# A change to a kernel

A Trainium2 kernel in raw Bass. Each change is traced through the code before it is run; then its result is given, and at the end why.

## The inputs

From the reference program:

~~~python
kernel_name = 'mk_adaln_ffn_d2_seqx_r8_1b1389'
~~~

The reference program's inputs, by name, type and shape:

~~~text
x: float32 [64, 32, 512]
itok_B_8_3872: int32 [64]
itok_B_3_7: int32 [64]
L0_cond_log_dt: float32 [32]
L0_cond_C: float32 [32, 64, 2]
L0_cond_log_A_real: float32 [32, 64]
L0_cond_A_imag: float32 [32, 64]
L0_cond_D: float32 [32]
L0_ffn_W_gate: float32 [1376, 512]
L0_ffn_W_up: float32 [1376, 512]
L0_ffn_W_down: float32 [512, 1376]
L1_cond_weight: float32 [8, 512, 512]
L1_ffn_route_w: float32 [8, 512]
L1_ffn_A: float32 [8, 16, 512]
L1_ffn_Bw: float32 [8, 512, 16]
~~~

## The kernel

This version passes the check below. Parts that the changes do not touch are left out, as marked.

~~~python
from contextlib import ExitStack
import concourse.bass as bass
from concourse import mybir
ALU = mybir.AluOpType
ACT = mybir.ActivationFunctionType
F32 = mybir.dt.float32
F32R = mybir.dt.float32r
I32 = mybir.dt.int32
AX_X = mybir.AxisListType.X
P = 128
B, H, L = 64, 32, 512
N_STATE = 64
D_FF = 1376
E, R = 8, 16
C = L // P
F = -(-D_FF // P)
ER = E * R
Z = E + ER
NA = 16
NB = L // NA
TOK = B * H
TILE = 512
NT = TOK // TILE
ND = NT // 2
BT = TILE // H
BD = 2 * BT
G = TILE // P
HALF = TILE // 2
GB = P // H
PAIRS = H // 2
KROW = P + L
QUARTER = 8
Y_FREE = 4
K_ID, K_A, K_E, K_B, K_L, K_SIGN, K_OFF, K_RANK, K_END = 0, 128, 144, 160, 192, 196, 197, 198, 206
# ... lines 35 to 41 stand in the diff
TWO_PI = 6.283185
W_A11, W_A12, W_A22, W_S1, W_S2, W_S3, W_S4 = range(7)
Y_B11, Y_B21, Y_B22, Y_T1, Y_T2, Y_T3, Y_T4 = range(7)
Y_ORDER = (Y_B11, Y_T1, Y_T2, Y_B21, Y_T3, Y_T4, Y_B22)
PART_A, PART_C, PART_B, PART_D = 1, 2, 3, 4
PARTS = 4
DOWN = ([("sum", "B11", "A11", g) for g in range(3)] + [("rest", "B21", "A12", g) for g in range(2)]
        + [("sum", "T2", "S2", g) for g in range(3)] + [("rest", "B21", "A12", 2)] + [("sum", "T3", "S3", g) for g in range(3)]
        + [("rest", "L11", "A11", None), ("sum", "L11", "A21", None)] + [("sum", "T4", "A22", g) for g in range(3)]
        + [("odd", "T1", "S1", g) for g in range(3)] + [("odd", "L12", "A21", None), ("odd", "L12", "S3", None)]
        + [("odd", "B22", "S4", g) for g in range(3)])
DOWN_PAIRS = {0: (1, 2), 1: (0, 3), 2: (4,), None: (5,)}
DOWN_H = list(dict.fromkeys((h, g) for _, h, _, g in DOWN))
DOWN_T = [("T1", 0), ("T3", 0), ("T1", 1), ("T1", 2), ("T2", 0), ("T2", 1), ("T4", 0), ("T2", 2), ("T3", 1),
          ("T3", 2), ("T4", 1), ("T4", 2)]
# ... lines 57 to 63 stand in the diff
        def sb(name, shape, dt, off=None):
            size = 4
            for n in shape[1:]:
                size *= n
            if off is None:
                off, at[0] = at[0], at[0] + -(-size // 32) * 32
            return nc.alloc_sbuf_tensor_at(name, shape, dt, offset=off)
        def region(size):
            off, at[0] = at[0], at[0] + size
            return off
        def sem(name):
            return ctx.enter_context(nc.semaphore(name))
        def ps(name):
            return ctx.enter_context(nc.psum_tensor(name, [P, 512], F32))
        MBYTES = GB * C * Z * 4
        AWBYTES = C * Z * 4
        r_y, r_uy, r_h = region(57344), region(H * 1024 + 512), region(14 * 2048)
        r_whi, r_wlo = region(14336), region(14336)
        r_st, r_sum = region(8192), region(8192)
        r_t, r_x = region(7 * 2048), region(8192)
        r_mb, r_wht = region(MBYTES), region(5120)
        y_hi = sb("y_hi", [P, 7, 2, TILE], F32R, r_y)
        y_lo = sb("y_lo", [P, 7, 2, TILE], F32R, r_y + 28672)
        uy = sb("uy", [P, ND, H, C, BD], F32, r_uy)
        h_a = sb("h_a", [P, 8, TILE], F32, r_uy)
        h_b = sb("h_b", [P, 14, TILE], F32, r_h)
        w_hi = sb("w_hi", [P, 2, 7, 2 * P], F32R, r_whi)
        w_lo = sb("w_lo", [P, 2, 7, 2 * P], F32R, r_wlo)
        stage = sb("stage", [P, 2, 2, C * P], F32, r_st)
        sums = sb("sums", [P, 2, 4, 2 * P], F32, r_sum)
        t_quarter = sb("t_quarter", [P, 4, 2, QUARTER * BT], F32, r_h + 8192)
        t_half = sb("t_half", [P, 4, 2, 2 * QUARTER * BT], F32, r_sum)
        p1_sb, base_sb0, base_sb1, both_sb = (sb(n, [P, TILE], F32, r_t + 2048 * i)
                                              for i, n in enumerate(("p1_sb", "base_sb0", "base_sb1", "both_sb")))
        gate_e, gate_o, up_o = (sb(n, [P, TILE], F32, r_t + 2048 * (4 + i)) for i, n in enumerate(("gate_e", "gate_o", "up_o")))
        base_sb = [base_sb0, base_sb1]
        hs_hi = [sb("hs_hi0", [P, TILE], F32R, r_whi + 7168), sb("hs_hi1", [P, TILE], F32R, r_whi + 11264)]
        hs_lo = [sb("hs_lo0", [P, TILE], F32R, r_whi + 9216), sb("hs_lo1", [P, TILE], F32R, r_wlo + 11264)]
        r_ds = region(4096)
        ds = [sb("ds0", [P, 2, L], F32R, r_ds), sb("ds1", [P, 2, L], F32R, r_wlo + 7168),
              sb("ds2", [P, 2, L], F32R, r_st), sb("ds3", [P, 2, L], F32R, r_st + 4096)]
        wd_raw = sb("wd_raw", [P, 2, L], F32, r_x)
        wd_pair = sb("wd_pair", [P, 2, L], F32R, r_x + 4096)
        ws_raw = sb("ws_raw", [P, 4, 2, 2 * P], F32, r_mb)
        ws = sb("ws", [P, 4, 2, 2 * P], F32R, r_mb)
        dh_hi = [sb(f"dh_hi{i}", [P, 2, TILE], F32R, o) for i, o in enumerate((r_sum, r_whi + 7168, r_whi))]
        dh_lo = [sb(f"dh_lo{i}", [P, 2, TILE], F32R, o) for i, o in enumerate((r_sum + 4096, r_wlo + 7168, r_wlo))]
        t2 = [sb("t2_0", [P, 2, TILE], F32, r_t + 8704), sb("t2_1", [P, 2, TILE], F32, r_y + 53248)]
        dw = [sb(f"dw{i}", [P, 2, 2 * P], F32R, o) for i, o in enumerate((r_ds, r_ds + 2048, r_st, r_st + 2048, r_st + 4096, r_st + 6144,
                                                                        r_whi + 11264, r_wlo + 11264))]
        x1 = [sb("x1_0", [P, C, TILE], F32, r_x), sb("x1_1", [P, C, TILE], F32, r_uy + 16384)]
        out_half = sb("out_half", [P, 4, 2, HALF], F32, r_uy + 57344)
        mb0 = sb("mb0", [P, GB, C, Z], F32, r_mb)
        mb1 = sb("mb1", [P, GB, C, Z], F32, r_t)
        mb2 = sb("mb2", [P, GB, C, Z], F32, r_uy + 24576)
        mby = [sb(f"mby{i}", [P, GB, C, Z], F32, r_y + i * MBYTES) for i in range(6)]
        wht_hi = sb("wht_hi", [P, TILE], F32R, r_wht)
# ... lines 121 to 127 stand in the diff
        best = sb("best", [P, 2, E], F32)
        cand = sb("cand", [P, 2, E], F32)
        first = sb("first", [P, 2, 1], F32)
        chosen = sb("chosen", [P, 2, E], F32)
        rw = sb("rw", [P, 2, E], F32)
        dk_sb = sb("dk_sb", [1, H], F32)
        assert at[0] <= nc.sbuf_top, (at[0], nc.sbuf_top)
        we_sb = [sb(f"we_sb{i}", [P, C, C, P], F32, r_h + 8192 * i) for i in range(3)]
        we_sb.append(sb("we_sb3", [P, C, C, P], F32, r_st))
        we_a = sb("we_a", [P, C // 2, C, P], F32, r_whi + 7168)
# ... lines 138 to 144 stand in the diff
        phase = sb("phase", [P, 2048], F32, r_y)
        whole = sb("whole", [P, 2048], F32, r_y + 8192)
        expo = sb("expo", [P, H, NA + NB], F32, r_y + 16384)
        u_tab = sb("u_tab", [P, H, NA], F32, r_y + 22528)
        v_tab = sb("v_tab", [P, H, NB], F32, r_y + 24576)
        q_tab = sb("q_tab", [P, H, NA], F32, r_y + 28672)
        par = sb("par", [P, 5, H], F32, r_y + 30720)
        small = sb("small", [P, 40, H], F32, r_y + 31360)
        len_sb = sb("len_sb", [P, B], I32, r_y + 36480)
        id_sb = sb("id_sb", [1, B], I32, r_y + 36736)
        idle_sb = sb("idle_sb", [P, P], F32, r_y + 36992)
        zero = sb("zero", [H, P], F32, r_y + 37504)
        id_neg = small[0:1, 36:38, :].rearrange("p a h -> p (a h)")
        id_fit = small[0:1, 38:40, :].rearrange("p a h -> p (a h)")
        ident = con[:, K_ID:K_ID + P]
        bk = [ps(f"bk{i}") for i in range(8)]
        sum_ps, rest_ps, odd_ps = [bk[0], bk[1]], bk[2], [bk[3], bk[4]]
        s_ps, z_ps = bk[6], bk[7]
        conv_ps = [bk[0], bk[1], bk[3], bk[4]]
        aw_ps = [[bk[2], bk[5]], [bk[6], bk[7]]]
        k_ps = conv_ps[0:2]
        down_even, down_odd = [bk[5], bk[1], bk[4], bk[2]], [bk[0], bk[3], bk[5], bk[1]]
        down_ps = {"sum": (bk[5], bk[1]), "rest": (bk[4], bk[2]), "odd": (bk[0], bk[3])}
        end_z = [bk[2], bk[4]]
        k_dram = nc.dram_tensor("k_dram", [H, KROW], F32)
# ... lines 170 to 179 stand in the diff
        ut_in = sem("ut_in")
        toep_in = [sem(f"toep_in{i}") for i in range(4)]
        stage_in = [sem(f"stage_in{i}") for i in range(2)]
        wd_in = [sem(f"wd_in{i}") for i in range(2)]
        x1_in = [sem(f"x1_in{i}") for i in range(2)]
        mb0_in, mb1_in, mb2_in = sem("mb0_in"), sem("mb1_in"), sem("mb2_in")
        ds_out, ds_in = sem("ds_out"), [sem(f"ds_in{i}") for i in range(4)]
        mby_in = [sem(f"mby_in{i}") for i in range(6)]
        out_done, last_out = sem("out_done"), sem("last_out")
        k_out, aw_out, aw_out_late = sem("k_out"), [sem(f"aw_out{i}") for i in range(4)], sem("aw_out_late")
        s_step = sem("s_step")
        s4d, s4d_em, sin_done, exp_done = sem("s4d"), sem("s4d_em"), sem("sin_done"), sem("exp_done")
        s4d_at = {}
        u_done, v_done = sem("u_done"), sem("v_done")
        k_done, k_ready, mask_done, ids_done = sem("k_done"), sem("k_ready"), sem("mask_done"), sem("ids_done")
        aw_done, aw_copied = sem("aw_done"), sem("aw_copied")
        conv_done, y_done = sem("conv_done"), sem("y_done")
        t_done, yhi_done, ylo_done = sem("t_done"), sem("yhi_done"), sem("ylo_done")
        sums_done, whi_done, wlo_done = sem("sums_done"), sem("whi_done"), sem("wlo_done")
        p1_done, p2_done, p3_done, p4_done = sem("p1_done"), sem("p2_done"), sem("p3_done"), sem("p4_done")
        p5_done, p6_done, p7_done = sem("p5_done"), sem("p6_done"), sem("p7_done")
        p1_copied, base_copied, both_copied = sem("p1_copied"), sem("base_copied"), sem("both_copied")
        gate_e_done, gate_o_done, up_o_done = sem("gate_e_done"), sem("gate_o_done"), sem("up_o_done")
        silu_e_done, silu_o_done = sem("silu_e_done"), sem("silu_o_done")
        h_e_done, h_o_done = sem("h_e_done"), sem("h_o_done")
        hshi_done, hslo_done, wdhi_done, wdlo_done = sem("hshi_done"), sem("hslo_done"), sem("wdhi_done"), sem("wdlo_done")
        step_done, chunk_done = sem("step_done"), sem("chunk_done")
        ws_step, ws_sums, ws_hi, ws_lo, ws_out = sem("ws_step"), sem("ws_sums"), sem("ws_hi"), sem("ws_lo"), sem("ws_out")
        dw_in = [sem(f"dw_in{i}") for i in range(SLOTS)]
        dt_done, dhhi_done, dhlo_done, down_done, down_added = (sem("dt_done"), sem("dhhi_done"), sem("dhlo_done"), sem("down_done"),
                                                                sem("down_added"))
        x1_done = sem("x1_done")
        z_done, wh_done, wht_ps, wht_done = sem("z_done"), sem("wh_done"), sem("wht_ps"), sem("wht_done")
        whtlo_done, b2hi_done, b2lo_done = sem("whtlo_done"), sem("b2hi_done"), sem("b2lo_done")
        o_done, out_ready, route = sem("o_done"), sem("out_ready"), sem("route")
        end_x1, end_zs, end_wh, end_wht_ps = sem("end_x1"), sem("end_zs"), sem("end_wh"), sem("end_wht_ps")
        end_wht, end_whtlo, end_o, end_out = sem("end_wht"), sem("end_whtlo"), sem("end_o"), sem("end_out")
        def over(i, n):
            return small[:, i, :].unsqueeze(2).to_broadcast([P, H, n])
        def index(k, n):
            return con[:, k:k + n].unsqueeze(1).to_broadcast([P, H, n])
        def tab(t, at_, n):
            return t[:, at_:at_ + H * n].rearrange("p (h n) -> p h n", n=n)
# ... lines 223 to 261 left out
                return h_b[:, i:i + 1, :]
            i = {"B11": 0, "T1": 0, "B12": 1, "T3": 1, "B21": 2, "T4": 2, "B22": 3}[block]
            if g == 2:
                return h_b[:, 8 + i:9 + i, :]
            return [h_a, h_b][g][:, 0:8, :].rearrange("p (n k) t -> p n k t", k=4)[:, :, i, :]
        def h_made(eng, odd, second, g):
            f = F - 1 if g is None else 2 * max(DOWN_PAIRS[g]) + second
            eng.wait_ge(h_o_done if odd else h_e_done, F + f + 1)
        def t_count(block, g):
            return DOWN_T.index((block, g)) + 1
        def lo_count(block, g):
            return DOWN_H.index((block, g)) + 1
        def left_h(eng, j):
            eng.wait_ge(down_done, 2 * (j + (j >= 12) + (j >= 19)) + 2)
        def ds_at(m):
            d, j = divmod(m, 2 * F)
            return j % 4, 16 * (d * (6 if j % 4 < 2 else 5) + j // 4 + 1)
        END_X1 = [(0, slice(0, BT)), (1, slice(0, BT // 2)), (1, slice(BT // 2, BT))]
        END_CHUNKS = (2, 3, 0, 1)
        END_DVE = [("route", 0, 0), ("route", 1, 0), ("wht", 0, 0), ("wht", 1, 0),
                   ("out", 0, 0), ("out", 0, 1), ("out", 1, 0), ("out", 1, 1)]
        END_PE = [("z", 0, 0), ("z", 1, 0), ("z", 0, 1), ("z", 1, 1), ("wht", 0, 0), ("warm", 0, 0), ("wht", 1, 0),
                  ("out", 0, 0), ("out", 0, 1), ("out", 1, 0), ("out", 1, 1)]
        def end_bank(a, k):
            return down_ps[("sum", "odd")[a]][k]
        def group_mb(t, g):
            if t == 0:
                return [mb0, mb1][g % 2], [mb0_in, mb1_in][g % 2], 64 * (g // 2 + 1)
            if t == 1:
                return [mb0, mb2][g % 2], [mb0_in, mb2_in][g % 2], 64 * (g // 2 + [3, 1][g % 2])
            if t == 2 and g == 0:
                return mb0, mb0_in, 64 * 5
            if t == 3 and g == 3:
                return mb1, mb1_in, 64 * 3
            i = g - 1 if t == 2 else g + 3
            return mby[i], mby_in[i], 64
        block = ctx.enter_context(nc.Block())
# ... lines 299 to 309 stand in the diff
            def load_we(e):
                if e >= 4:
                    sp.wait_ge(aw_done, e - 3)
                sp.dma_start(we_sb[WE_SLOT[e]][:, :, :, :], we[e]).then_inc(we_in[e], 16)
            def load_u(q):
                if q:
                    sp.wait_ge(ut_in, 16 * q)
                heads = slice(8 * q, 8 * q + 8)
                sp.dma_start(uy[:, :, heads, :, :], ut[:, :, heads]).then_inc(ut_in, 16)
            load_we(2)
            load_we(3)
            sp.dma_start(dk_sb[:, :], d_skip).then_inc(rows_in, 16)
            sp.dma_start(len_sb[:, :], lens).then_inc(rows_in, 16)
            sp.dma_start(id_sb[:, :], ids).then_inc(rows_in, 16)
            load_we(4)
            load_we(5)
            def load_w(d, f):
                if d == 0 and f < 2:
                    sp.wait_ge(aw_done, 4)
                elif f < 2:
                    left_step(sp, 2 * F - 4 + f)
                else:
                    sp.wait_ge(wlo_done, part_count(d, f - 2, PART_B))
                    sp.wait_ge(sums_done, d * F + f - 1)
                sp.dma_start(stage[:, f % 2, :, :].rearrange("p g k -> p (g k)"), wgu[f]).then_inc(stage_in[f % 2], 16)
            load_we(6)
            load_u(0)
            load_w(0, 0)
            load_w(0, 1)
            sp.dma_start(we_a[:, :, :, :], we[E - 1][:, 0:C // 2]).then_inc(we_a_in, 16)
            sp.wait_ge(k_ready, 2)
            sp.dma_start(k_dram[:, 0:P], zero[:, :]).then_inc(k_out, 16)
            sp.dma_start(k_dram[:, P:KROW].rearrange("h (a b) -> a h b", a=NA), k_sb[:, :, :]).then_inc(k_out, 16)
            sp.wait_ge(k_out, 32)
            def load_toep(pair):
                if pair >= 4:
                    sp.wait_ge(conv_done, pair - 3)
                sp.dma_start(toep[:, pair % 4, :, :],
                             bass.AP(k_dram, pair * 2 * KROW + 1, [[1, P], [KROW, 2], [1, L]])).then_inc(toep_in[pair % 4], 16)
            def load_wd(f):
# ... lines 350 to 352 left out
                sp.dma_start(wd_raw[:, f % 2, :], wd[f]).then_inc(wd_in[f % 2], 16)
# ... lines 354 to 395 left out
            def load_x(t):
                sp.dma_start(x1[t % 2][:, :, :], xt[t * C:(t + 1) * C].rearrange("c p d -> p c d")).then_inc(x1_in[t % 2], 16)
# ... lines 398 to 405 left out
            sp.dma_start(we_sb[0][:, C // 2:C, :, :], we[E - 1][:, C // 2:C]).then_inc(we_in[E - 1], 16)
# ... lines 407 to 410 left out
            sp.dma_start(b2_raw[:, :], b2).then_inc(b2_in, 16)
# ... lines 412 to 416 left out
            sp.wait_ge(aw_copied, E)
            sp.dma_start(aw_dram[:, 4 * C * Z:E * C * Z], aw_sb[:, :, :, :].rearrange("p e c z -> p (e c z)")).then_inc(aw_out_late, 16)
# ... lines 419 to 455 left out
            last = NT * C - C
            for i in range(4):
                a, k = divmod(i, 2)
                sp.wait_ge(end_out, i + 1)
                sp.dma_start(out[last + 2 * k:last + 2 * k + 2, :, a * HALF:(a + 1) * HALF].rearrange("c p d -> p c d"),
# ... lines 461 to 463 left out
        def dve_pick(dve, n, bank):
            logits = bank[:, :].rearrange("p (i k) -> p i k", i=2)[:, :, 0:E]
            dve.tensor_reduce(mx[:, :, :], logits, AX_X, ALU.max).then_inc(route, 1)
            dve.wait_ge(route, n * 6 + 1)
            dve.tensor_tensor(best[:, :, :], logits, mx[:, :, :].to_broadcast([P, 2, E]), ALU.is_ge).then_inc(route, 1)
            dve.wait_ge(route, n * 6 + 2)
            dve.tensor_tensor(cand[:, :, :], best[:, :, :], con[:, K_RANK:K_RANK + E].unsqueeze(1).to_broadcast([P, 2, E]),
# ... lines 471 to 474 left out
            dve.tensor_tensor(chosen[:, :, :], cand[:, :, :], first[:, :, :].to_broadcast([P, 2, E]), ALU.is_equal).then_inc(route, 1)
            dve.wait_ge(route, n * 6 + 5)
            dve.tensor_tensor(rw[:, :, :], chosen[:, :, :], mx[:, :, :].to_broadcast([P, 2, E]), ALU.mult).then_inc(route, 1)
            dve.wait_ge(route, n * 6 + 6)
        def dve_weigh(dve, bank):
            prods = bank[:, :].rearrange("p (i k) -> p i k", i=2)[:, :, E:Z].rearrange("p i (e r) -> p i e r", e=E)
            return dve.tensor_tensor(wh[:, :, :].rearrange("p i (e r) -> p i e r", e=E), prods,
                                     rw[:, :, :].unsqueeze(3).to_broadcast([P, 2, E, R]), ALU.mult)
# ... lines 483 to 595 left out
        def dve_end(dve, step, a, k):
# ... lines 597 to 608 left out
            if step == "out":
                dve.wait_ge(end_o, 2 * a + k + 1)
                rows, sums_ = (v.rearrange("p (c h b) -> p c h b", c=2, h=H) for v in
                               (out_half[:, 2 * a + k, :, :].rearrange("p c t -> p (c t)"), end_bank(a, k)[:, :]))
                x = x1[1][:, ds, :].rearrange("p c (h b) -> p c h b", b=BT)[:, :, :, seq]
                dve.tensor_tensor(rows, sums_, x, ALU.add).then_inc(end_out, 1)
# ... lines 615 to 667 left out
        def dve_gate_up(dve, d):
            for f in range(F + 1):
# ... lines 670 to 706 left out
                if d == 0 and f == 2:
                    dve.wait_ge(b2hi_done, 1)
                    dve.tensor_tensor(b2_lo[:, :], b2_raw[:, :], b2_hi[:, :].bitcast(F32), ALU.subtract).then_inc(b2lo_done, 1)
# ... lines 710 to 759 left out
        def dve_s4d(dve):
# ... lines 761 to 802 left out
            dve.wait_ge(par_in, 16)
# ... lines 804 to 810 left out
            s4d_at["exponent"] = count[s4d]
            def side():
                yield from exp_parts(s4d_em, al, S(21), S(22), S(23), S(24), S(25))
                tt(s4d_em, S(24), S(24), S(25), ALU.mult)
                yield
                ts(s4d_em, S(25), S(25), -1.0, None, ALU.add)
                yield
                tt(s4d_em, S(24), S(24), S(25), ALU.add)
                yield
                stt(s4d_em, S(28), ar, 0.5, ar, ALU.mult, ALU.mult, wait=False)
                stt(s4d_em, S(29), ai, 0.5, ai, ALU.mult, ALU.mult, wait=False)
                yield
                tt(s4d_em, S(28), S(28), S(29), ALU.add)
                yield
                seen(s4d_em)
                step(s4d_em, dve.reciprocal(S(28), S(28)))
                step(s4d_em, dve.tensor_scalar(par[:, 4:5, :], par[:, 4:5, :], con[:, K_SIGN:K_SIGN + 1], None, ALU.mult))
                yield
            em_steps = side()
            def em_step():
                next(em_steps, None)
            ts(s4d, S(10), wi, INV_2PI, None, ALU.mult)
            em_step()
            ts(s4d, S(11), S(10), ROUND, ROUND, ALU.add, ALU.subtract)
            em_step()
            tt(s4d, S(16), S(10), S(11), ALU.subtract)
            em_step()
            ts(s4d, S(12), S(16), 0.25, ROUND, ALU.add, ALU.add)
            em_step()
            ts(s4d, S(12), S(12), ROUND, -0.25, ALU.subtract, ALU.add)
            em_step()
            tt(s4d, S(17), S(16), S(12), ALU.subtract)
            s4d_at["angle"] = count[s4d]
            em_step()
            ts(s4d, S(10), S(16), float(NB), None, ALU.mult)
            em_step()
            ts(s4d, S(11), S(10), ROUND, ROUND, ALU.add, ALU.subtract)
# ... lines 848 to 854 stand in the diff
            em_step()
            ts(s4d, phase[:, 512:1024], phase[:, 0:512], 0.25, None, ALU.add)
            em_step()
            ts(s4d, phase[:, 1024:2048], phase[:, 1024:2048], con[:, K_OFF:K_OFF + 1], None, ALU.add)
            em_step()
            ts(s4d, whole[:, :], phase[:, :], ROUND, ROUND, ALU.add, ALU.subtract)
            em_step()
            tt(s4d, phase[:, :], phase[:, :], whole[:, :], ALU.subtract)
            s4d_at["turns"] = count[s4d]
            for _ in em_steps:
                pass
            seen(s4d_em)
            em, pair = S(24), "p a h -> p (a h)"
            dve.wait_ge(sin_done, 2)
            siny, cosy, sinh = S(18), S(19), S(20)
            tt(s4d, S(26), em, cosy, ALU.mult, wait=False)
            tt(s4d, S(30), sinh, sinh, ALU.mult, wait=False)
            stt(s4d, S(27), em, 1.0, siny, ALU.add, ALU.mult, wait=False)
            stt(s4d, S(26), S(30), -2.0, S(26), ALU.mult, ALU.add)
            def twice(i, w=1):
                return (small[:, i, :] if isinstance(i, int) else i).unsqueeze(1).to_broadcast([P, 2, H])
            tt(s4d, S(30, 2), S(26, 2), twice(5), ALU.mult)
            tt(s4d, S(32, 2), S(26, 2), twice(par[:, 2, :]), ALU.mult, wait=False)
            tt(s4d, S(34), S(33), S(30), ALU.subtract)
            tt(s4d, S(35), S(31), S(32), ALU.add, wait=False)
            tt(s4d, S(34, 2), S(34, 2), twice(28), ALU.mult)
            tt(s4d, S(30, 2), S(34, 2), twice(par[:, 3, :]), ALU.mult)
            tt(s4d, S(32, 2), S(34, 2), twice(par[:, 4, :]), ALU.mult, wait=False)
            tt(s4d, S(26), S(30), S(33), ALU.add)
            tt(s4d, S(27), S(31), S(32), ALU.subtract, wait=False)
            dve.wait_ge(sin_done, 3)
            tt(s4d, u_tab[:, :, :], tab(phase, 512, NA), over(26, NA), ALU.mult)
            tt(s4d, q_tab[:, :, :], tab(phase, 0, NA), over(27, NA), ALU.mult, wait=False)
            tt(s4d, u_tab[:, :, :], u_tab[:, :, :], q_tab[:, :, :], ALU.add)
            dve.wait_ge(exp_done, H)
            seen(s4d)
# ... lines 891 to 893 left out
        def _(dve):
# ... lines 895 to 897 left out
            for i in range(C):
                last = dve.tensor_scalar(mask[:, :, i, :], len_sb[:, :].rearrange("p (d b) -> p d b", d=ND),
                                         con[:, K_L + i:K_L + i + 1], None, ALU.is_gt)
            last.then_inc(mask_done, 1)
            dve.tensor_scalar(id_neg, id_sb[:, :], 0.0, float(E), ALU.is_lt, ALU.mult).then_inc(mask_done, 1)
# ... lines 903 to 905 left out
            dve.tensor_scalar(id_row[:, :], id_fit, 0.0, float(E - 1), ALU.max, ALU.min).then_inc(ids_done, 1)
            dve.memset(zero[:, :], 0.0).then_inc(k_ready, 1)
            dve.wait_ge(k_done, 1)
            dve.tensor_copy(k_sb[:, 0:H // 2, :].rearrange("a h b -> a (h b)"), k_ps[0][0:NA, :]).then_inc(k_copied, 1)
# ... lines 910 to 913 left out
            for pair in range(PAIRS):
                q, s = divmod(pair, 4)
                dve.wait_ge(conv_done, pair + 1)
                for k in range(2):
                    last = dve.tensor_tensor(uy[:, :, 2 * pair + k, :, :].rearrange("p d c b -> p d (c b)"),
                                             conv_ps[s][:, k * C * B:(k + 1) * C * B].rearrange("p (d x) -> p d x", d=ND),
                                             mask[:, :, :, :].rearrange("p d c b -> p d (c b)"), ALU.mult)
                last.then_inc(y_done, 1)
# ... lines 922 to 1010 left out
        def act_gate_up(act, d):
            for f in range(F + 1):
# ... lines 1013 to 1043 left out
                if n == 0:
                    copy_aw(act, E - 1)
# ... lines 1046 to 1048 left out
                if d == 0 and f == 2:
                    act.wait_ge(b2_in, 16)
                    act.activation(b2_hi[:, :], b2_raw[:, :], ACT.Copy).then_inc(b2hi_done, 1)
                if d == 0 and f < F:
                    act_split_wd(act, f)
                    if f % 2 or f == F - 1:
                        act_split_ws(act, f // 2)
                if d and f == F - 1:
                    act_down_hi(act, 1)
                if f >= 1:
                    act.wait_ge(gate_o_done, n)
                    act.activation(gate_o[:, :], gate_o[:, :], ACT.Silu).then_inc(silu_o_done, 1)
                if f == F - 1 and d == 0:
                    act_split_step(act, 0)
        def act_down(act, t):
            for f in range(2 if t % 2 == 0 else 0, F):
                act_split_step(act, t * F + f)
                if t == 0:
                    for i in range((f - 2) * 10 // 9, (f - 1) * 10 // 9):
                        act_split_y(act, 1, i // 7, i % 7)
                if t == 1 and f < 4:
                    act_split_y(act, 1, 1, f + 3)
                if t == 1 and f == 10:
                    act_wht(act, 0)
            if t == 1:
                for part in (PART_A, PART_C, PART_B, PART_D):
                    act_split_w(act, 1, 0, part)
        def copy_aw(act, e):
            act.wait_ge(aw_done, e + 1)
            if e >= 4:
                act.wait_ge(aw_out[e % 4], 16)
            for k in range(2):
                last = act.activation(aw_sb[:, e % 4, 2 * k:2 * k + 2, :].rearrange("p c z -> p (c z)"),
                                      aw_ps[e % 2][k][:, 0:2 * Z], ACT.Copy)
            last.then_inc(aw_copied, 1)
        @block.scalar
        def _(act):
            act.wait_ge(zeros_done, 1)
            act.activation(mx[:, 0, :], idle_sb[:, 0:1], ACT.Exp)
            def exps(first, end):
# ... lines 1089 to 1095 stand in the diff
            copy_aw(act, 1)
            act.wait_ge(s4d, s4d_at["angle"])
            act.activation(small[:, 18:20, :], small[:, 16:18, :], ACT.Sin, scale=TWO_PI).then_inc(sin_done, 1)
            act.activation(small[:, 20, :], small[:, 16, :], ACT.Sin, scale=TWO_PI / 2).then_inc(sin_done, 1)
            act.wait_ge(s4d, s4d_at["turns"])
            act.activation(phase[:, :], phase[:, :], ACT.Sin, scale=TWO_PI).then_inc(sin_done, 1)
            copy_aw(act, 2)
            for e in range(3, 5):
                copy_aw(act, e)
            act.wait_ge(k_done, 1)
            act.activation(k_sb[:, H // 2:H, :].rearrange("a h b -> a (h b)"), k_ps[1][0:NA, :], ACT.Copy).then_inc(k_copied, 1)
            for e in range(5, E - 1):
                copy_aw(act, e)
            for f in range(2):
                for part in (PART_A, PART_C, PART_B, PART_D):
                    act_split_w(act, 0, f, part)
            for q in range(4):
                for i in range(len(Y_ORDER) if q < 3 else 4):
                    act_split_y(act, 0, q, i)
            act_gate_up(act, 0)
            act_down(act, 0)
            act_down(act, 1)
            act_gate_up(act, 1)
            act_down_pairs(act)
            for a in range(2):
                tok = slice(a * HALF, (a + 1) * HALF)
                act.wait_ge(end_wht_ps, a + 1)
                act.wait_ge(o_done, (NT - 1) * C)
                act.activation(wht_hi[:, tok], [s_ps, z_ps][a][:, 0:HALF], ACT.Copy).then_inc(end_wht, 1)
        @block.gpsimd
        def _(pool):
            def blocks_of_y(q):
                heads, n = y_heads(0, q), 4 * q
                pool.tensor_tensor(t_at(0, Y_T1), y_raw(0, None, heads), y_raw(0, Y_B11, heads), ALU.subtract).then_inc(t_done, 1)
                pool.wait_ge(t_done, n + 1)
                pool.tensor_tensor(t_at(0, Y_T2), y_raw(0, Y_B22, heads), t_at(0, Y_T1), ALU.subtract).then_inc(t_done, 1)
                pool.tensor_tensor(t_at(0, Y_T3), y_raw(0, Y_B22, heads), y_raw(0, None, heads), ALU.subtract).then_inc(t_done, 1)
# ... lines 1133 to 1163 left out
            def gather(t, g):
                slot, arrived, _ = group_mb(t, g)
                for j in range(GB):
                    b = t * BT + g * GB + j
                    e = pool.value_load(id_row[0:1, b:b + 1], min_val=0, max_val=E - 1)
                    pool.dma_start(slot[:, j, :, :], aw_dram[:, bass.ds(e * (C * Z), C * Z)].rearrange("p (c z) -> p c z", c=C)).then_inc(arrived, 16)
            for e in range(4):
                pool.wait_ge(aw_copied, e + 1)
                pool.dma_start(aw_dram[:, e * C * Z:(e + 1) * C * Z],
# ... lines 1173 to 1216 left out
        def pe_z(pe, t, g, bank, chunks, order=tuple(range(C))):
# ... lines 1218 to 1220 left out
            for c in chunks:
                rows = x1[t % 2][:, c, :].rearrange("p (h b) -> p b h", b=BT)
                for j in range(GB):
                    last = pe.matmul(bank[H * j:H * j + H, (g % 2) * 256:(g % 2) * 256 + Z], rows[:, g * GB + j, :], mb[:, j, c, :],
                                     start=(g % 2 == 0 and c == order[0]), stop=(c == order[-1]), tile_position=(0, H * j), skip_group_check=True)
            return last
        def pe_turn(pe, rows, first):
            for i in range(2):
                b = first + i * GB
                last = pe.transpose(rows.rearrange("p (h b) -> p b h", h=H)[:, b:b + GB, :], wh[:, i, :], ident)
            return last
        def pe_expand(pe, c, out_ps, tok, start):
# ... lines 1233 to 1235 left out
            return pe.matmul(out_ps, b2_lo[:, d], wht_hi[:, tok], start=False, stop=True, skip_group_check=True)
        def pe_logits(pe, t, g):
            if g == 0:
# ... lines 1239 to 1244 left out
                else:
                    pe.wait_ge(aw_copied, E)
# ... lines 1247 to 1261 left out
        def pe_end(pe, step, a, k):
# ... lines 1263 to 1268 left out
            if step == "z":
                pe.wait_ge(end_x1, 2 + a if k else 1)
                for g in (2 * a, 2 * a + 1):
                    last = pe_z(pe, t, g, end_z[a], (k,), END_CHUNKS)
                if k:
                    last.then_inc(end_zs, 1)
# ... lines 1275 to 1281 left out
            if step == "out":
                if k == 0:
                    pe.wait_ge(end_whtlo, a + 1)
                for i in range(2):
                    last = pe_expand(pe, 2 * k + i, end_bank(a, k)[:, i * HALF:(i + 1) * HALF], tok, i == 0)
                last.then_inc(end_o, 1)
        def pe_block(pe, bank, f, w, y, start):
            for c in range(2):
                rows = slice(c * P, (c + 1) * P)
                pe.matmul(bank[:, :], w_hi[:, f % 2, w, rows], y_hi[:, y, c, :], start=(start and c == 0), stop=False, skip_group_check=True)
                pe.matmul(bank[:, :], w_hi[:, f % 2, w, rows], y_lo[:, y, c, :], start=False, stop=False, skip_group_check=True)
                last = pe.matmul(bank[:, :], w_lo[:, f % 2, w, rows], y_hi[:, y, c, :], start=False, stop=(c == 1), skip_group_check=True)
            return last
# ... lines 1295 to 1353 left out
        def pe_even_rest(pe, d, f):
            if f == 0:
                pe_y(pe, d, Y_B21)
            if d == 0 and f == 0:
                pe.wait_ge(aw_copied, E - 1)
# ... lines 1359 to 1395 left out
        def pe_down(pe, t):
            banks = [down_even, down_odd][t % 2]
            for f in range(F):
# ... lines 1399 to 1410 left out
                for c in range(C):
                    if f == 0:
                        pe_down_bank(pe, t, c)
                    last = pe_down_chunk(pe, m, c, banks[c][:, :], slice(0, TILE), f == 0, f == F - 1)
                    if f == F - 1:
                        last.then_inc(chunk_done, 1)
                if f < F - 1:
                    last.then_inc(step_done, 1)
        def pe_down_step(pe, step, chunks):
# ... lines 1420 to 1424 left out
            for c in chunks:
# ... lines 1426 to 1445 left out
                for i in range(n):
                    u = DOWN_UNIT[step] + i
                    if c == 0:
                        pe.wait_ge(dw_in[u % SLOTS], 16 * (u // SLOTS + 1))
                    w, first_ = dw[u % SLOTS], step in (0, 3, 17) and i == 0
                    out_ps, d = down_ps[bank][c][:, :], slice(c * P, (c + 1) * P)
                    pe.matmul(out_ps, w[:, 0, d], hi[:, i, :], start=first_, stop=False, skip_group_check=True)
                    pe.matmul(out_ps, w[:, 0, d], lo[:, i, :], start=False, stop=False, skip_group_check=True)
                    last = pe.matmul(out_ps, w[:, 1, d], hi[:, i, :], start=False, stop=True, skip_group_check=True)
                last.then_inc(down_done, 1)
        def pe_down_pairs(pe):
            for step in range(19):
                pe_down_step(pe, step, range(2))
            pe_logits(pe, 2, 0)
            pe_logits(pe, 2, 1)
            pe_down_step(pe, 19, range(2))
            pe_down_step(pe, 20, range(2))
            pe_wht(pe, 2, 0)
            pe_logits(pe, 2, 2)
            pe_logits(pe, 2, 3)
            pe_down_step(pe, 21, range(2))
            for step in (22, 23, 24):
                pe_down_step(pe, step, (0,))
            pe_wht(pe, 2, 1)
            pe_down_step(pe, 22, (1,))
            pe_out(pe, 2, 0)
            pe_out(pe, 2, 1)
            pe_down_step(pe, 23, (1,))
            pe_out(pe, 2, 2)
            pe_out(pe, 2, 3)
            pe_end(pe, "z23", 0, 0)
            pe_end(pe, "z23", 1, 0)
            pe_down_step(pe, 24, (1,))
        @block.tensor
        def _(pe):
            pe.sem_inc(y_done, Y_FREE)
            def aw(e, parts=range(C)):
                if e >= 2 and 0 in parts:
                    pe.wait_ge(aw_copied, e - 1)
# ... lines 1485 to 1503 stand in the diff
            pe.wait_ge(v_done, 1)
            for h in range(H):
                bank = k_ps[h // (H // 2)]
                col = (h % (H // 2)) * NB
                last = pe.matmul(bank[0:NA, col:col + NB], u_tab[:, h, :], v_tab[:, h, :], start=True, stop=True)
            last.then_inc(k_done, 1)
            aw(5)
            aw(6)
            aw(7, range(2))
            def conv(pair, s):
                pe.wait_ge(toep_in[s], (pair - s) * 4 + 16)
                pe.wait_ge(y_done, pair - 3 + Y_FREE)
                for k in range(2):
                    cols = conv_ps[s][:, k * C * B:(k + 1) * C * B].rearrange("p (d x) -> p d x", d=ND)
                    for i in range(C):
                        last = pe.matmul(cols[:, :, i * BD:C * BD], toep[:, s, k, i * P:(i + 1) * P],
                                         uy[:, :, bass.ds(pair * 2 + k, 1), 0:C - i, :].rearrange("p d o c b -> p d (o c b)"),
                                         start=(k == 0 and i == 0), stop=(i == C - 1), skip_group_check=True)
                last.then_inc(conv_done, 1)
            with pe.Fori(0, PAIRS // 4) as i:
                pe.wait_ge(ut_in, i * 16 + 16)
                for s in range(4):
                    conv(i * 4 + s, s)
            aw(7, range(2, C))
            pe_gate_up(pe, 0)
            pe_down(pe, 0)
            pe_down(pe, 1)
            pe_gate_up(pe, 1)
            pe_down_pairs(pe)
            for step, a, k in END_PE:
                pe_end(pe, step, a, k)
def kernel(**inputs):
    import numpy as np
    import concourse.bacc as bacc
    from concourse.bass_utils import run_bass_kernel_spmd
    def a(name):
        return np.asarray(inputs[name])
    x = a("x")
    ut = x.reshape(ND, BD, H, C, P)[..., ::-1].transpose(4, 0, 2, 3, 1)
    xt = x.reshape(NT, BT, H, C, P).transpose(0, 3, 4, 2, 1).reshape(NT * C, P, TILE)
    def pad(w):
        return np.pad(w, ((0, F * P - D_FF), (0, 0)))
    wgu = np.stack([pad(a(n)).reshape(F, P, C, P).transpose(0, 3, 2, 1) for n in ("L0_ffn_W_gate", "L0_ffn_W_up")], 2)
    wd = pad(a("L0_ffn_W_down").T).reshape(F, P, L)
    we = a("L1_cond_weight").reshape(E, C, P, C, P).transpose(0, 2, 3, 1, 4)
    ra = np.concatenate([a("L1_ffn_route_w"), a("L1_ffn_A").reshape(ER, L)]).T.reshape(C, P, Z).transpose(1, 0, 2)
    b2 = a("L1_ffn_Bw").transpose(0, 2, 1).reshape(ER, L)
    re, im = a("L0_cond_C")[..., 0].T, a("L0_cond_C")[..., 1].T
    def twice(m):
        return np.concatenate([m, m])
    params = np.stack([np.broadcast_to(a("L0_cond_log_dt"), (P, H)), twice(a("L0_cond_log_A_real").T), twice(a("L0_cond_A_imag").T),
                       np.concatenate([re, im]), np.concatenate([im, re])], 1)
    consts = np.zeros((P, K_END), np.float32)
    consts[:, K_ID:K_ID + P] = np.eye(P)
    consts[:, K_A:K_A + NA] = np.arange(NA)
    consts[:, K_E:K_E + NA] = np.arange(NA) * NB
    consts[:, K_B:K_B + NB] = np.arange(NB)
    consts[:, K_L:K_L + C] = np.arange(L).reshape(C, P).T
    consts[:, K_SIGN] = np.repeat([1, -1], N_STATE)
# ... lines 1563 to 1571 stand in the diff
    aps = {k: nc.dram_tensor(k, v.shape, mybir.dt.from_np(v.dtype), kind="ExternalInput").ap() for k, v in arrays.items()}
    out = nc.dram_tensor("out", (NT * C, P, TILE), F32, kind="ExternalOutput").ap()
    build(nc, out=out, **aps)
    r = run_bass_kernel_spmd(nc, [arrays], core_ids=[0])
    o = r.results[0]["out"].reshape(NT, C * P, TILE)
    tiles = [o[t].reshape(L, H, BT).transpose(2, 1, 0) for t in range(NT - 1)]
    tiles.append(o[NT - 1].reshape(L, 2, H, BT // 2).transpose(1, 3, 2, 0).reshape(BT, H, L))
    return np.concatenate(tiles)
~~~

## The check

Each version is built for the chip and then run in the instruction-level simulator with its race detector on. The run must end, and the outputs must be finite and agree with the reference within bounds. A version can fail by a data race, a semaphore race, a deadlock, NaN or inf, wrong values, a read of memory that it has not written, or a refusal by the build. The simulator fills memory that was never written with NaN and refuses most reads of bytes that still belong to an earlier tile.

## Change 1, to the kernel above

~~~diff
--- before.py
+++ after.py
@@ -35,7 +35,7 @@
 LOG2E = 1.4426950408889634
 LN2_HI = 0.693359375
 LN2_LO = -2.12194440054690583e-4
-IDLE_PRODUCTS = 12
+IDLE_PRODUCTS = 10
 WARM_PRODUCTS = 5
 ROUND = 12582912.0
 INV_2PI = 0.15915494309189535
@@ -57,7 +57,7 @@
 DOWN_X = [(2, 0, 0), (7, 1, 0), (11, 1, 2), (12, 0, 0), (16, 0, 2), (20, 1, 2)]
 DOWN_UNIT = [sum(len(DOWN_PAIRS[g]) for _, _, _, g in DOWN[:i]) for i in range(len(DOWN) + 1)]
 SLOTS = 8
-def build(nc, params, consts, d_skip, lens, ids, ut, xt, wgu, wd, we, ra, b2, out):
+def build(nc, params, head0, head1, d_skip, lens, ids, ut, xt, wgu, wd, we, b2, out):
     ctx = ExitStack()
     with ctx:
         at = [16512]
@@ -121,7 +121,8 @@
         wht_lo = sb("wht_lo", [P, TILE], F32R, r_wht + 2048)
         wh = sb("wh", [P, 2, ER], F32, r_wht + 4096)
         b2_hi = sb("b2_hi", [P, L], F32R)
-        b2_lo = sb("b2_lo", [P, L], F32R)
+        r_b2 = region(2048)
+        b2_lo = sb("b2_lo", [P, L], F32R, r_b2)
         con = sb("con", [P, K_END], F32)
         id_row = sb("id_row", [1, B], I32)
         mx = sb("mx", [P, 2, 1], F32)
@@ -138,7 +139,10 @@
         WE_SLOT = (0, 1, 2, 3, 0, 1, 2, 0)
         b2_raw = sb("b2_raw", [P, L], F32, r_h + 24576)
         aw_sb = sb("aw_sb", [P, 4, C, Z], F32, r_mb)
-        ra_sb = sb("ra_sb", [P, C, Z], F32, r_wht)
+        head0_sb = sb("head0_sb", [P, C * Z + L], F32, r_wht)
+        head1_sb = sb("head1_sb", [P, L + K_END], F32, r_b2)
+        ra_sb = head0_sb[:, 0:C * Z].rearrange("p (c z) -> p c z", c=C)
+        we_heads = [t[:, i:i + L].rearrange("p (c k) -> p c k", c=C) for t, i in ((head0_sb, C * Z), (head1_sb, 0))]
         toep = sb("toep", [P, 4, 2, L], F32, r_t)
         k_sb = sb("k_sb", [NA, H, NB], F32, r_x + 2048)
         mask = sb("mask", [P, ND, C, BD], F32, r_h + 26624)
@@ -170,10 +174,9 @@
         aw_dram = nc.dram_tensor("aw_dram", [P, E * C * Z], F32)
         ds_dram = nc.dram_tensor("ds_dram", [F, P, 2 * L], F32)
         ws_dram = nc.dram_tensor("ws_dram", [6, P, 4 * L], F32)
-        par_in, con_in, ra_in, b2_in = sem("par_in"), sem("con_in"), sem("ra_in"), sem("b2_in")
+        par_in, head0_in, head1_in, b2_in = sem("par_in"), sem("head0_in"), sem("head1_in"), sem("b2_in")
         zeros_done = sem("zeros_done")
         rows_in, k_copied = sem("rows_in"), sem("k_copied")
-        we_part = [sem(f"we_part{i}") for i in range(C)]
         we_half = [sem(f"we_half{i}") for i in range(2)]
         we_in = [sem(f"we_in{e}") for e in range(E)]
         we_a_in, aw_half = sem("we_a_in"), sem("aw_half")
@@ -299,11 +302,9 @@
         @block.sync
         def _(sp):
             sp.dma_start(par[:, :, :], params).then_inc(par_in, 16)
-            sp.dma_start(ra_sb[:, :, :], ra).then_inc(ra_in, 16)
-            for k in range(C):
-                sp.dma_start(we_sb[0][:, k, :, :], we[0][:, k]).then_inc(we_part[k], 16)
-                if k == 1:
-                    sp.dma_start(con[:, :], consts).then_inc(con_in, 16)
+            sp.dma_start(head0_sb[:, :], head0).then_inc(head0_in, 16)
+            sp.dma_start(head1_sb[:, :], head1).then_inc(head1_in, 16)
+            sp.dma_start(we_sb[0][:, C // 2:C, :, :], we[0][:, C // 2:C]).then_inc(we_in[0], 16)
             for k in range(2):
                 rows = slice(k * C // 2, (k + 1) * C // 2)
                 sp.dma_start(we_sb[1][:, rows, :, :], we[1][:, rows]).then_inc(we_half[k], 16)
@@ -848,7 +849,7 @@
             em_step()
             tt(s4d, S(15), S(10), S(11), ALU.subtract)
             em_step()
-            dve.wait_ge(con_in, 16)
+            dve.wait_ge(head1_in, 16)
             tt(s4d, tab(phase, 1024, NB), over(16, NB), index(K_B, NB), ALU.mult)
             em_step()
             tt(s4d, tab(phase, 0, NA), over(15, NA), index(K_A, NA), ALU.mult, wait=False)
@@ -1089,7 +1090,7 @@
                 for h in range(first, end):
                     act.activation(expo[:, h, :], con[:, K_E:K_E + NA + NB], ACT.Exp, scale=small[:, 8, h:h + 1]).then_inc(exp_done, 1)
             act.wait_ge(s4d, s4d_at["exponent"])
-            act.wait_ge(con_in, 16)
+            act.wait_ge(head1_in, 16)
             exps(0, 16)
             copy_aw(act, 0)
             exps(16, H)
@@ -1485,19 +1486,20 @@
                 if e >= 2:
                     pe.wait_ge(we_a_in if e == E - 1 and 0 in parts else we_in[e], 16)
                 for ic in parts:
-                    if e == 0:
-                        pe.wait_ge(we_part[ic], 16)
+                    if e == 0 and ic:
+                        pe.wait_ge(head1_in if ic == 1 else we_in[0], 16)
                     if e == 1 and ic % 2 == 0:
                         pe.wait_ge(we_half[ic // 2], 16)
                     for oc in range(C):
-                        rows = we_a if e == E - 1 and ic < C // 2 else we_sb[WE_SLOT[e]]
-                        last = pe.matmul(aw_ps[e % 2][ic // 2][:, (ic % 2) * Z:(ic % 2 + 1) * Z], rows[:, ic, oc, :],
+                        rows = (we_heads[ic][:, oc, :] if e == 0 and ic < C // 2 else
+                                (we_a if e == E - 1 and ic < C // 2 else we_sb[WE_SLOT[e]])[:, ic, oc, :])
+                        last = pe.matmul(aw_ps[e % 2][ic // 2][:, (ic % 2) * Z:(ic % 2 + 1) * Z], rows,
                                          ra_sb[:, oc, :], start=(oc == 0), stop=(oc == C - 1))
                 last.then_inc(aw_done if C - 1 in parts else aw_half, 1)
             pe.wait_ge(zeros_done, 1)
             for _ in range(IDLE_PRODUCTS):
                 pe.matmul(z_ps[:, 0:P], idle_sb[:, :], idle_sb[:, :], start=True, stop=True)
-            pe.wait_ge(ra_in, 16)
+            pe.wait_ge(head0_in, 16)
             for e in range(5):
                 aw(e)
             pe.wait_ge(u_done, 1)
@@ -1563,9 +1565,10 @@
     consts[:, K_OFF] = np.repeat([0.25, 0.5], N_STATE)
     consts[:, K_RANK:K_RANK + E] = E - np.arange(E)
     arrays = {
-        "params": params, "consts": consts, "d_skip": a("L0_cond_D").reshape(1, H),
+        "params": params, "head0": np.concatenate([ra.reshape(P, C * Z), we[0][:, 0].reshape(P, L)], 1),
+        "head1": np.concatenate([we[0][:, 1].reshape(P, L), consts], 1), "d_skip": a("L0_cond_D").reshape(1, H),
         "lens": np.broadcast_to(a("itok_B_8_3872"), (P, B)), "ids": a("itok_B_3_7").reshape(1, B),
-        "ut": ut, "xt": xt, "wgu": wgu.reshape(F, P, 2 * C * P), "wd": wd, "we": we, "ra": ra, "b2": b2,
+        "ut": ut, "xt": xt, "wgu": wgu.reshape(F, P, 2 * C * P), "wd": wd, "we": we, "b2": b2,
     }
     nc = bacc.Bacc("TRN2", target_bir_lowering=False, num_devices=1)
     arrays = {k: np.ascontiguousarray(v) for k, v in arrays.items()}
~~~

### Trace

1. The diff, in order.
 - `IDLE_PRODUCTS` goes from 12 to 10. This touches `z_ps`, which is bk[7].
 - The `build` signature drops `consts` and `ra`, and adds `head0` and `head1`.
 - `b2_lo` moves to an explicit offset `r_b2 = region(2048)`.
 - `ra_sb` becomes a view of `head0_sb` at `r_wht`. `head1_sb` is placed at `r_b2`. `we_heads` holds two views of [P, 4, 128].
 - Semaphores `con_in`, `ra_in` and `we_part[0..3]` go; `head0_in` and `head1_in` come.
 - The sync loads change: `head0`, `head1`, and the second half of `we_sb[0]` on `we_in[0]`.
 - The DVE and ACT waits on `con_in` become waits on `head1_in`.
 - The PE function `aw` gets new waits and a new stationary operand.
 - The host packs `head0` and `head1`.

2. Idle products. The loop issues ten matmuls with `start=True, stop=True` instead of twelve, all into `z_ps[:, 0:P]`, after `zeros_done`. No semaphore counts them, so no later value shifts. Bank 7 is next used by `aw_ps[1][1]` from the same PE queue, and its first matmul per region has `start=(oc == 0)`. Closed.

3. Extent of `head0_sb`. Z = 8 + 128 = 136, and C*Z = 544. The row is 544 + 512 = 1056 floats, 4224 bytes, and `r_wht` is a region of 5120 bytes. The neighbours `aw_sb` (4*544*4 = 8704 bytes, exactly MBYTES) and `r_ds` are not reached. Inside the region it covers `wht_hi` (0 to 2048), `wht_lo` (2048 to 4096) and the first 128 bytes of `wh` (4096 to 5120).

4. Can `wht_lo` or `wh` be written while PE still reads the new bytes 2176 to 4224? Those bytes are `we_heads[0]`, read only when e is 0 and ic is 0, in the first `aw` call. `wh` comes from `dve_weigh`, which multiplies a bank of logits that PE makes after all the `aw` products: `pe_gate_up(pe, 0)` follows `aw(7, range(2, C))`. `wht_lo` comes later still, from the transposed `wh`. The skill's TensorE page states that matmuls start and complete in program order, so a completion from those later products covers the first ones. The overwriting comes from the data flow long after expert 0.

5. Extent of `head1_sb`. The row is 512 + 206 = 718 floats, 2872 bytes, starting at `r_b2`. `region(2048)` advances `at[0]` by exactly 2048, with no intervening allocation, so `con` starts at `r_b2 + 2048`. `con` takes 206*4 = 824 bytes, rounded to 832. Float 512 of `head1_sb` therefore lands on `con[:, 0]`, and the last float on `con[:, 205]`. The end, 2872, is inside 2880, so `id_row` is not touched. `b2_lo` was 2048 bytes before as well, so the total does not grow.

6. Who writes `con` now? No DMA names it, but `head1_sb[:, 512:718]` writes its bytes. The host concatenates `we[0][:, 1].reshape(P, L)` first and `consts` second, which agrees with that offset. `consts` is complete by then: the `K_RANK` line stands before `arrays`. The constants arrive intact.

7. Can `b2_lo` be written before PE has read `we_heads[1]`, bytes 0 to 2048 of `r_b2`? DVE writes `b2_lo` under `dve.wait_ge(b2hi_done, 1)`. ACT increments that in `act_gate_up(act, 0)` at f = 2, after `copy_aw(act, 0)` with `act.wait_ge(aw_done, 1)`. `aw_done` is raised by the last matmul of expert 0 (ic = 3), which follows the ic = 1 reads. The chain PE to ACT to DVE is complete.

8. Waits in `aw`, by hand for e = 0. Before the loop, `pe.wait_ge(head0_in, 16)` covers both `ra_sb` and `we_heads[0]`, so ic = 0 needs no wait. For ic = 1, `head1_in` is awaited at 16. For ic = 2 and ic = 3, `we_in[0]` is awaited at 16, and the second wait is already met. Each semaphore has one DMA adding 16, so each value can be met only by full completion. For e = 1, `we_half` is untouched. For e >= 2, `we_in[e]` is as before. For e = 7, ic 0 and 1 take `we_a` and ic 2 and 3 take `we_sb[0]`.

9. Does anyone else increment `we_in[0]`? `load_we` is called with 2, 3, 4, 5 and 6, and the late load increments `we_in[E - 1]`. Index 0 belongs to the new load alone.

10. `we_sb[0]` now has only rows 2 and 3 filled for expert 0. Is an unwritten row read? The operand expression sends e = 0, ic < 2 to `we_heads`. Expert 4 uses slot 0 after `load_we(4)`, which waits `aw_done >= 1` and fills all four rows. That wait also puts the refill behind the landed half and its PE reads. Expert 7 reads only rows 2 and 3 of the slot.

11. Operand shapes. `head0_sb[:, 544:1056]` rearranged with c = 4 gives [P, 4, 128], so `we_heads[0][:, oc, :]` is [128, 128] in SBUF, fp32, unit step. `ra_sb[:, oc, :]` is [128, 136]. The output slice has 136 columns, and two of them end at 272, under 512. The partitions come from dim 0 in all of them.

12. Host layout. `we` is [E, P, C(ic), C(oc), P] after `transpose(0, 2, 3, 1, 4)`, so `we[0][:, 0]` is [P, oc, k], the same block `we_sb[0][:, 0, oc, :]` used to hold. `ra` is [P, C, Z], flattened in the order that the `(c z)` view takes back. Keyword names in `arrays` equal the new signature.

13. Readers of `con`. DVE keeps its wait at the same place, now on `head1_in`, and ACT keeps its own before `exps(0, 16)`. The `K_SIGN` read in `side()` runs in a late segment. Nine segments precede the wait, and the yields of `exp_parts` are left out, but the edge has the same position and the new semaphore covers the same bytes. PE uses `ident` after its own `head1_in` wait. Uses of `con_in` in left-out lines cannot be seen; every printed one is renamed.

14. Sync order. The three loads carry no waits before them, so no cycle can arise; nothing on the queue waits for PE until `load_we(4)`, whose `aw_done` depends only on loads issued earlier and on `zeros_done`.

15. Weighing. The riskiest new access is the `head1_sb` DMA into the bytes of `b2_lo` and `con`. Its placement is exact at 2048 bytes, and `aw_done` to `b2hi_done` orders the later overwrite. No fault was found, and the forecast is that the version passes.

Verdict before the run: it passes the check (chance of passing: 95 in 100).

### Result

The version read memory that it had not written, or went out of bounds.

~~~text
RuntimeError: Attempt to read data for sbuf tensor con_112 (id: 69) accessed memory that's potentially conflicting with
  - head1_sb_129 (line 70, 
~~~

## Trying a fix

The message refuses a read through `con_112` (id 69) because its bytes conflict with `head1_sb_129`. Line 70, attached to `head1_sb_129`, is the `alloc_sbuf_tensor_at` return in `sb`; the rest of the message is cut. `r_b2 = region(2048)` puts the separate tensor `con` at `r_b2 + 2048`, exactly where float 512 of `head1_sb` lies. The change removed the DMA into `con[:, :]`, so only the `head1` DMA fills these bytes, and they belong to `head1_sb`. After `head1_in`, DVE and ACT still read through `con`. Step 6 checks bytes but not ownership. The repair can make every reader use the tensor that the DMA wrote. Defining `con` as a slice of `head1_sb` mends all readers, `ident` included; `ra_sb` and `we_heads` already are such views. The allocation must still reserve 2048 + 832 bytes.

~~~diff
--- before.py
+++ after.py
@@ -122,7 +122,6 @@
         wh = sb("wh", [P, 2, ER], F32, r_wht + 4096)
         b2_hi = sb("b2_hi", [P, L], F32R)
-        r_b2 = region(2048)
+        r_b2 = region(2880)
         b2_lo = sb("b2_lo", [P, L], F32R, r_b2)
-        con = sb("con", [P, K_END], F32)
         id_row = sb("id_row", [1, B], I32)
         mx = sb("mx", [P, 2, 1], F32)
@@ -142,4 +141,5 @@
         head0_sb = sb("head0_sb", [P, C * Z + L], F32, r_wht)
         head1_sb = sb("head1_sb", [P, L + K_END], F32, r_b2)
+        con = head1_sb[:, L:L + K_END]
         ra_sb = head0_sb[:, 0:C * Z].rearrange("p (c z) -> p c z", c=C)
         we_heads = [t[:, i:i + L].rearrange("p (c k) -> p c k", c=C) for t, i in ((head0_sb, C * Z), (head1_sb, 0))]
~~~

Reads of the constants now name the tensor that the `head1` DMA wrote, at the same addresses. The region of 2880 bytes replaces 2048 plus 832, so `id_row` and the total stay where they were; no count or wait changes. The later write of `b2_lo` takes only the first 2048 bytes and should leave the constants readable if ownership goes by bytes. A left-out use that needs a tensor rather than a view, or a hidden ordering fault, remains a small risk. Chance of passing: 90 in 100.

The patched version passed the check.

The run confirms that reads through a view of `head1_sb` are accepted, `K_RANK` reads in the end routing, after the write of `b2_lo`, included; the patched version was not run on a chip. The patch only quiets the check: addresses, data, waits and the 2880 reserved bytes are the same as before. It gives up no part of the change.

## Why change 1 failed

The rule that decides the case comes from the check's text and the message: most reads through one tile are refused where the bytes still belong to another, whatever they hold. Before the change `sp.dma_start(con[:, :], consts)` wrote the constants under the name that their readers use.

A chip would not be harmed by this (not run there). The Trainium skill's SBUF page describes an operand as a start address with steps and counts, and its DMA page says the data has landed once the full 16 has arrived, which the readers await on `head1_in`; for the `K_SIGN` read in `side()` that order rests on the left-out yields of `exp_parts`, and its place relative to the wait is the one it had in the passing kernel.

The trace in hindsight. Step 6 met the fault and closed it wrongly: "No DMA names it, but `head1_sb[:, 512:718]` writes its bytes", ending with "The constants arrive intact". It assumed that equal bytes are enough.

The printed code held a contrast: the same diff turned `ra_sb` into a view, `head0_sb[:, 0:C * Z]`, and made `we_heads` views as well, while `con` stayed a separate allocation that had lost its only printed writer. Step 13 repeated the slip with "the new semaphore covers the same bytes". Step 15 named the right bytes, but as a write by the `head1_sb` DMA and not as a read through `con`, and tested only placement and the later overwrite. The arithmetic of step 5 is right, and the patched version keeps it.

To carry over. When several loads are merged into one wider tensor, check that each old name is a view of it and not a second allocation at the same address; correct bytes and waits do not satisfy a checker that tracks which tensor owns them.
